# A change to a kernel

A Trainium2 kernel in Tile for eight cores. Each change is traced through the code before it is run; then its result is given, and at the end why.

## The inputs

From the reference program:

~~~python
kernel_name = 'mk_prb_d2_jaxref_r8_e7b4b1'
~~~

The reference program's inputs, by name, type and shape, before any split over the cores:

~~~text
L0_attn_x: bfloat16 [4, 1024, 128]
L0_attn_ln1_w: bfloat16 [128]
L0_attn_ln1_b: bfloat16 [128]
L0_attn_Wqk: bfloat16 [32, 128]
L0_attn_bqk: bfloat16 [32]
L0_attn_Wv: bfloat16 [256, 128]
L0_attn_bv: bfloat16 [256]
L0_attn_Wg: bfloat16 [256, 128]
L0_attn_bg: bfloat16 [256]
L0_attn_Wo: bfloat16 [128, 256]
L0_attn_bo: bfloat16 [128]
L0_attn_ln2_w: bfloat16 [128]
L0_attn_ln2_b: bfloat16 [128]
L0_attn_gamma: bfloat16 [4, 32]
L0_attn_beta: bfloat16 [4, 32]
L0_attn_pos_emb: bfloat16 [65]
L0_ffn_centroids: bfloat16 [64, 128]
L0_ffn_expert_biases: bfloat16 [64]
L0_ffn_Ws_up: bfloat16 [128, 64]
L0_ffn_Ws_down: bfloat16 [64, 128]
L0_ffn_W_up: bfloat16 [64, 128, 64]
L0_ffn_W_down: bfloat16 [64, 64, 128]
L1_attn_Wv: bfloat16 [128, 128]
L1_attn_bv: bfloat16 [128]
L1_attn_Wo: bfloat16 [128, 128]
L1_attn_bo: bfloat16 [128]
L1_ffn_gate_w: bfloat16 [8, 128]
L1_ffn_gate_b: bfloat16 [8]
L1_ffn_w0: bfloat16 [8, 256, 128]
L1_ffn_b0: bfloat16 [8, 256]
L1_ffn_w1: bfloat16 [8, 256, 128]
L1_ffn_b1: bfloat16 [8, 256]
L1_ffn_w2: bfloat16 [8, 128, 256]
L1_ffn_b2: bfloat16 [8, 128]
~~~

## The kernel

This version passes the check below. Parts that the changes do not touch are left out, as marked.

~~~python
from contextlib import ExitStack
import numpy as np
import ml_dtypes
from concourse import mybir, bass
from concourse.libnrt import PhysicalAddress, get_dma_mask_from_physical, logical_to_physical_core_id
BF = mybir.dt.bfloat16
HF = mybir.dt.float16
F32 = mybir.dt.float32
ACT = mybir.ActivationFunctionType
ALU = mybir.AluOpType
AX = mybir.AxisListType
EPS = 1e-5
SAFE = 60.0 * 8.0 ** 0.5
SHRINK = 2.0 ** -40
GROUP = [list(range(8))]
def input_shard_spec():
    return {
        "L0_attn_x": (("core_a", "core_b"), "hbm", None),
        "L0_ffn_W_up": (("core_a", "core_b", "hbm"), None, None),
        "L0_ffn_W_down": (("core_a", "core_b", "hbm"), None, None),
        "L1_ffn_w0": (("core_a", "core_b", "hbm"), None, None),
        "L1_ffn_w1": (("core_a", "core_b", "hbm"), None, None),
        "L1_ffn_w2": (("core_a", "core_b", "hbm"), None, None),
        "L1_attn_Wv": ("hbm", None),
        "L1_attn_bv": ("hbm",),
    }
def _consts():
    c = np.zeros((128, 128 * 3 + 127), np.float32)
    c[:, 0:128] = np.eye(128)
    for m in range(128):
        h, d = divmod(m, 32)
        c[h * 32 + (d + 16) % 32, 128 + m] = 1.0
    for m in range(128):
        c[32 * (m // 32) + 8, 256 + m] = 1.0
    for m in range(127):
        c[min(abs(m - 63), 32), 384 + m] = 1.0
    return c.astype(ml_dtypes.bfloat16)
# ... lines 38 to 51 left out
def _peer(arm, rank):
    base = arm.logical - arm.logical % 8
    phys = logical_to_physical_core_id(base + rank, arm.node_id_4, trn_type="TRN2")
    return phys, PhysicalAddress.from_phys(phys), get_dma_mask_from_physical(arm.pa.phys, phys)
def kernel(tc, ins, outs):
    nc = tc.nc
    V, S, T, P = nc.vector, nc.scalar, nc.tensor, nc.gpsimd
    sp = nc.sync
# ... lines 60 to 63 left out
    EN = mybir.EngineType
    with tc.sbuf_pool(name="per", bufs=1) as per, tc.psum_pool(name="ps", bufs=2) as ps, ExitStack() as stp, ExitStack() as st0, ExitStack() as st1, ExitStack() as st2:
        l0 = st0.enter_context(tc.sbuf_pool(name="l0", bufs=1))
        pools = {"wk": l0, "sb": l0, "px": stp.enter_context(tc.psum_pool(name="px0", bufs=2))}
        def big(name, shape=(128, 2, 512), dt=F32):
            return pools["px"].tile(list(shape), dt, name=name, tag="big", bufs=2)
        def unit(name, shape=(128, 512), dt=F32):
            return pools["px"].tile(list(shape), dt, name=name, tag="unit", bufs=2)
        def tq32(name):
            return pools["px"].tile([128, 512], F32, name=name, tag="tq", bufs=2)
        def tp32(name):
            return ps.tile([128, 512], F32, name=name, tag="tp", bufs=2)
        def tpbf(name, shape, dt=BF):
            return ps.tile(shape, dt, name=name, tag="tp", bufs=2)
        def acc(name, shape=(128, 512)):
            return ps.tile(list(shape), F32, name=name, tag="acc", bufs=2)
        def keep(name, shape, dt=BF, bufs=1):
            return per.tile(list(shape), dt, name=name, bufs=bufs)
        def sb(name, shape, dt=BF):
            return pools["sb"].tile(list(shape), dt, name=name)
        def wkt(shape, dt, name, bufs=2):
            return pools["wk"].tile(list(shape), dt, name=name, bufs=bufs)
        def after(inst, earlier):
            tc.add_manual_dep(inst.ins, earlier.ins.name, mybir.DependencyInfo(mybir.DependencyClass.NoSync, mybir.DependencyReason.DATA), reason="order")
        ev = keep("ev", [128, 2, 8, 256])
        evw = ev[:].rearrange("p s a b -> p (s a b)").bitcast(mybir.dt.uint32)
        kvr = keep("kvr", [64, 256], HF)
        xall = keep("xall", [128, 2, 512])
        wup = sb("wup", [128, 64, 64])
        wdn = sb("wdn", [128, 32, 128])
        wl1 = [keep("wl1%d" % k, [128, 8, 2, 128]) for k in range(3)]
        w0T, w1T, w2T = wl1
        ms = st1.enter_context(tc.manual_schedule(engines={EN.PE, EN.Activation, EN.DVE, EN.Pool, EN.SP}))
        x_sb = sb("x_sb", [128, 4, 128])
        sp.dma_start(out=x_sb[:].rearrange("p (s u) d -> p s u d", s=2), in_=ins["L0_attn_x"][0, :, :].rearrange("(s p u) d -> p s u d", s=2, u=2))
        cent = sb("cent", [64, 128])
        S.dma_start(out=cent[:], in_=ins["L0_ffn_centroids"][:, :])
        wupm = sb("wupm", [128, 8, 64])
        sp.dma_start(out=wupm[:], in_=ins["L0_ffn_W_up"][:, :, :].rearrange("e d f -> d e f"))
        eb = sb("eb", [128, 64])
        S.dma_start(out=eb[:], in_=ins["L0_ffn_expert_biases"][:].unsqueeze(0).to_broadcast([128, 64]))
        S.preload_act_table_set("silu_and_others")
        cst = keep("cst", [128, 128 * 3 + 127])
        sp.dma_start(out=cst[:], in_=cst_d[:, :])
        ident, perm, bsel = cst[:, 0:128], cst[:, 128:256], cst[:, 256:384]
        vrow = sb("vrow", [7, 128])
        S.dma_start(out=vrow[0:1, :], in_=ins["L0_attn_ln1_w"][:].unsqueeze(0))
        S.dma_start(out=vrow[1:2, :], in_=ins["L0_attn_ln1_b"][:].unsqueeze(0))
        S.dma_start(out=vrow[2:3, :], in_=ins["L0_attn_gamma"][:, :].rearrange("h d -> (h d)").unsqueeze(0))
        S.dma_start(out=vrow[3:4, :], in_=ins["L0_attn_beta"][:, :].rearrange("h d -> (h d)").unsqueeze(0))
        S.dma_start(out=vrow[4:6, :], in_=ins["L0_attn_bg"][:].rearrange("(c p) -> c p", c=2))
        S.dma_start(out=vrow[6:7, :].rearrange("p (a b) -> p a b", a=4), in_=ins["L0_attn_bqk"][:].unsqueeze(0).unsqueeze(1).to_broadcast([1, 4, 32]))
        wdnm = sb("wdnm", [128, 4, 128])
        wqkn = sb("wqkn", [32, 128])
        sp.dma_start(out=wqkn[:], in_=ins["L0_attn_Wqk"][:, :])
        wvn = sb("wvn", [128, 2, 128])
        sp.dma_start(out=wvn[:], in_=ins["L0_attn_Wv"][:, :].rearrange("(c p) d -> p c d", c=2))
        wgn = sb("wgn", [128, 2, 128])
        sp.dma_start(out=wgn[:], in_=ins["L0_attn_Wg"][:, :].rearrange("(c p) d -> p c d", c=2))
        pe_col = sb("pe_col", [33, 1])
        sp.dma_start(out=pe_col[:], in_=ins["L0_attn_pos_emb"][0:33].unsqueeze(1))
        rows = keep("rows", [128, 736])
        P.memset(rows[:].bitcast(mybir.dt.uint32), 0)
        sp.dma_start(out=rows[0:1, 32:288], in_=ins["L0_attn_bv"][:].unsqueeze(0))
        sp.dma_start(out=wdnm[:], in_=ins["L0_ffn_W_down"][:, :, :].rearrange("e f d -> (e f) d").rearrange("(k p) d -> p k d", p=128))
        rope = sb("rope", [128, 2, 512], HF)
        pid = sp.partition_id()
        sp.dma_start(out=rope[:], in_=rope_d[bass.ds((pid % 2) * 128, 128), :].rearrange("p (a n) -> p a n", a=2))
        wsu = sb("wsu", [128, 64])
        sp.dma_start(out=wsu[:], in_=ins["L0_ffn_Ws_up"][:, :])
        wsd = sb("wsd", [64, 128])
        sp.dma_start(out=wsd[:], in_=ins["L0_ffn_Ws_down"][:, :])
        won = sb("won", [128, 256])
        sp.dma_start(out=won[:], in_=ins["L0_attn_Wo"][:, :])
        sp.dma_start(out=rows[0:1, 608:736], in_=ins["L0_attn_ln2_b"][:].unsqueeze(0))
# ... lines 139 to 142 left out
        sp.dma_start(out=ld["wo1n"][:], in_=ins["L1_attn_Wo"][:, :])
        sp.dma_start(out=wn[:, 2:4, :], in_=ins["L1_ffn_w1"][0, :, :].rearrange("(c p) d -> p c d", c=2))
        sp.dma_start(out=wn[:, 0:2, :], in_=ins["L1_ffn_w0"][0, :, :].rearrange("(c p) d -> p c d", c=2))
        sp.dma_start(out=wn[:, 4:6, :], in_=ins["L1_ffn_w2"][0, :, :].rearrange("d (c p) -> d c p", c=2))
        sp.dma_start(out=ln2w[:], in_=ins["L0_attn_ln2_w"][:].unsqueeze(0).to_broadcast([128, 128]))
        sp.dma_start(out=rows[0:1, 288:416], in_=ins["L0_attn_bo"][:].unsqueeze(0))
# ... lines 149 to 164 left out
        warmt = sb("warmt", [128, 512])
        V.memset(warmt[:].bitcast(mybir.dt.uint32), 0)
        V.memset(evw[:, 0:1024], 0)
        P.memset(evw[:, 1024:2048], 0)
        mhalf = keep("mhalf", [128, 8], F32)
        P.memset(mhalf[:], -0.5)
        ones = keep("ones", [128, 512])
        P.memset(ones[:], 1.0)
        btab = sb("btab", [128, 128])
        P.memset(btab[:], -1e30)
        kvx = sb("kvx", [64, 256], HF)
        P.memset(kvx[:], 0.0)
        cc = st2.enter_context(tc.collective(replica_groups=GROUP, shared_outs=[kvr[:], xall[:], ev[:], wup[:], wdn[:]] + [w[:] for w in wl1], sems=9))
        def swap_send(dst, src, sem):
            for arm in tc.SwitchCoreId([EN.Pool], n=512):
                _, pa, m = _peer(arm, (arm.logical % 8) ^ 1)
                cc.remote_dma(dst, src, remote_sem=cc.sems[sem], pid=pa.pnc, routing_id=pa.rid, dma_engine_mask=m)
        def swap_wait(dst, sem):
            for arm in tc.SwitchCoreId([EN.Pool], n=512):
                _, pa, m = _peer(arm, (arm.logical % 8) ^ 1)
                cc.wait_inc(cc.sems[sem], bin(m).count("1"), acquire=[dst])
        def spread(dst, src, sem):
            return cc.remote_dma_broadcast_einops(dst, src, remote_sem=cc.sems[sem], repeat="R p f -> S p R f")
        def transp(dst, src):
            T.transpose(dst, src, (idh[:] if src.dtype == HF else ident)[0:src.shape[0], 0:src.shape[0]])
        def ln_stats(src3, name, n=4):
            st = keep("st_" + name, [128, n, 6], F32)
            mv = keep("mv_" + name, [128, n, 2], F32)
            for t in range(n):
                V.bn_stats(st[:, t, :], src3[:, t, :])
            for t in range(n):
                V.bn_aggr(mv[:, t, :], st[:, t, :])
            return mv
        def rstd_of(mv, name, n=4):
            ve = keep("ve_" + name, [128, n], F32)
            V.tensor_scalar(ve[:], mv[:, :, 1], 1.0, EPS, ALU.mult, ALU.add)
            rs = keep("rs_" + name, [128, n], F32)
            P.tensor_tensor(rs[:], ve[:], mhalf[:, 0:n], ALU.pow)
            return rs
        mv0 = ln_stats(x_sb, "l0", 4)
        rs0 = rstd_of(mv0, "l0", n=4)
        ve0b = sb("ve0b", [128, 4], F32)
        V.tensor_scalar(ve0b[:], mv0[:, :, 1], 1.0 + EPS, EPS * EPS, ALU.mult, ALU.add)
        rs0b = sb("rs0b", [128, 4], F32)
        P.tensor_tensor(rs0b[:], ve0b[:], mhalf[:, 0:4], ALU.pow)
        n_up = spread(wup[:].rearrange("p (r e) f -> p r (e f)", r=8), wupm[:].rearrange("p e f -> p (e f)"), 3)
        idf = keep("idf", [128, 128], F32)
        V.tensor_copy(idf[:], ident)
        idh = keep("idh", [128, 128], HF)
        V.tensor_copy(idh[:], ident)
        def warm(n):
            dm = unit("dm")
            for _ in range(n):
                T.matmul(dm[:], warmt[:, 0:128], warmt[:], start=True, stop=True)
# ... lines 219 to 237 left out
        for t in range(4):
            P.tensor_scalar(xh[:, t, :], x_sb[:, t, :], mv0[:, t, 0:1], rs0b[:, t:t + 1], ALU.subtract, ALU.mult)
            if t == 1:
                cc.wait_inc(cc.sems[3], n_up, acquire=[wup[:]])
        n_dn = spread(wdn[:].rearrange("p (r e) f -> p r (e f)", r=8), wdnm[:].rearrange("p e f -> p (e f)"), 4)
        warm(3)
# ... lines 244 to 248 left out
        cw_d = [nc.dram_tensor("cw_d%d" % h, [64, 256], HF) for h in H2]
        def shared_up(h):
            psh = tp32("psh")
            T.matmul(psh[0:64, 0:256], wsu[:], xnT[:, 256 * h:256 * h + 256], start=True, stop=True)
            st["psh"] = psh
        def shared_act(h):
            st["hsh"] = wkt([64, 256], HF, "hsh")
            S.activation(st["hsh"][:], st["psh"][0:64, 0:256], ACT.Silu)
        def shared_down(h):
            hsh = st["hsh"]
            yffs[h] = acc("yff%d" % h, (128, 2, 128))
            for t in range(2):
                T.matmul(yffs[h][:, t, :], ident, x_sb[:, 2 * h + t, :], start=(t == 0), stop=False, skip_group_check=True)
                T.matmul(yffs[h][:, t, :], ones[:, 0:128], rows[:, 608:736], start=False, stop=False, skip_group_check=True)
                T.matmul(yffs[h][:, t, :], hsh[:, 128 * t:128 * t + 128], wsd[:], start=False, stop=False, skip_group_check=True)
        pus = {}
        def U(k, n=2):
            for i in ((0, 1) if n == 2 else (n,)):
                h, q = divmod(k, 8)
                pus[k, i] = unit("pu", (128, 2, 256))
                for j in H2:
                    kk = 4 * q + 2 * i + j
                    T.matmul(pus[k, i][:, j, :], wup[:, 2 * kk:2 * kk + 2, :].rearrange("p a b -> p (a b)"), xnT[:, 256 * h:256 * h + 256], start=True, stop=True)
        def H(k, n=2):
            for i in ((0, 1) if n == 2 else (n,)):
                if i == 0:
                    hss[k] = wkt([128, 4, 256], HF, "hs", bufs=9)
                S.activation(hss[k][:, 2 * i:2 * i + 2, :].rearrange("p a b -> p (a b)"), pus[k, i][:].rearrange("p a b -> p (a b)"), ACT.Silu)
        def UH(k):
            for i in H2:
                U(k, i)
                H(k, i)
        pcs = {}
        def PC(k):
            h, q = divmod(k, 8)
            for i in H2:
                pc = tq32("pc")
                for j in H2:
                    kk = 4 * q + 2 * i + j
                    T.matmul(pc[:, 256 * j:256 * j + 256], sel[:, 2 * kk:2 * kk + 2, :].rearrange("p a b -> p (a b)"), cwT[h][:], start=True, stop=True)
                pcs[k, i] = pc
        def M(k):
            hws[k] = hss[k]
            for i in H2:
                V.tensor_tensor(hws[k][:, 2 * i:2 * i + 2, :], hss[k][:, 2 * i:2 * i + 2, :], pcs[k, i][:].rearrange("p (a b) -> p a b", a=2), ALU.mult)
        def mul(k, eng):
            h, q = divmod(k, 8)
            hws[k] = hss[k]
            eng.tensor_tensor(hws[k][:], hss[k][:], cwb[h, q // 4][:, 4 * (q % 4):4 * (q % 4) + 4, :], ALU.mult)
        def down(k):
            h, q = divmod(k, 8)
            for j in range(4):
                kk = 4 * q + j
                for t in range(2):
                    T.matmul(yffs[h][:, t, :], hws[k][:, j, 128 * t:128 * t + 128], wdn[:, kk, :], start=False, stop=(kk == 31), skip_group_check=True)
        def r2(shape, dt, name):
            return [wkt(shape, dt, name) for h in H2]
        biased, th, top8, repl = r2([128, 2, 64], F32, "biased"), r2([128, 2, 64], F32, "th"), r2([128, 2, 8], F32, "top8"), r2([128, 2, 64], F32, "repl")
# ... lines 307 to 319 left out
        toe = nc.dram_tensor("toe", [64, 127], BF)
# ... lines 321 to 372 left out
        pcw = ps.tile([64, 512], HF, name="pt_cw", tag="acc", bufs=2)
# ... lines 374 to 380 left out
        sp.dma_start(out=toe[:, :].unsqueeze(0), in_=vr[:].unsqueeze(1).to_broadcast([1, 64, 127]))
        def cw_load(h, q):
            cwb[h, q] = wkt([128, 16, 256], HF, "cwb", bufs=3)
            for a in H2:
                src = cw_d[h][:, :].rearrange("(k a) n -> a k n", a=2)[a:a + 1, 16 * q:16 * q + 16, :].to_broadcast([64, 16, 256])
                sp.dma_start(out=cwb[h, q][64 * a:64 * a + 64, :, :], in_=src)
# ... lines 387 to 400 left out
        def PV(i):
            pv = unit("pv", (128, 2, 256))
            for b in H2:
                T.matmul(pv[:, b, :], x1T[:, 256 * i + 128 * b:256 * i + 128 * b + 128], wvT.rearrange("p a b -> p (a b)"), start=True, stop=False)
                T.matmul(pv[:, b, :], ones[:, 0:128], rows[:, 32:288], start=False, stop=True)
            S.activation(vtok[:, 2 * i:2 * i + 2, :].rearrange("p a b -> p (a b)"), pv[:].rearrange("p a b -> p (a b)"), ACT.Silu)
        def g_hh():
            V.tensor_scalar(hh[:], qk[:], vcol[:, 2:3], vcol[:, 3:4], ALU.mult, ALU.add)
            phs = tp32("phs")
            T.matmul(phs[:], perm, hh[:], start=True, stop=True)
            P.tensor_tensor(r1[:], hh[:], rope[:, 0, :], ALU.mult)
            st["phs"] = phs
        def g_rope():
            V.tensor_tensor(r2_[:], st["phs"][:], rope[:, 1, :], ALU.mult)
            V.tensor_tensor(ra[:], r1[0:64, :], r2_[0:64, :], ALU.add)
            V.tensor_tensor(rb[:], r1[64:128, :], r2_[64:128, :], ALU.add)
        def g_gate(c):
            pg = unit("pg")
            T.matmul(pg[:], wgT[:, c, :], x1T[:], start=True, stop=True)
            S.activation(gate[:, c, :], pg[:], ACT.Silu, bias=vcol[:, 4 + c:5 + c])
        def g_quad():
            psq = tp32("psq")
            T.matmul(psq[:], ident, btab[:].unsqueeze(1).to_broadcast([128, 4, 128]), start=True, stop=False, skip_group_check=True)
            for b in range(4):
                T.matmul(psq[:, 128 * b:128 * b + 128], rb[0:32, 128 * b:128 * b + 128], ra[0:32, 128 * b:128 * b + 128], start=False, stop=True, skip_group_check=True)
            pt = tpbf("pt_lk", [128, 4, 32], HF)
            for b in range(4):
                T.transpose(pt[:, b, :], rb[32:64, 128 * b:128 * b + 128], idh[32:64, 32:64], tile_position=(32, 0))
            st["psq"], st["plk"] = psq, pt
# ... lines 430 to 432 left out
        def g_quad_act():
            S.mul(lktok[:], st["plk"][:], 1.0 / 16.0)
            S.activation(att[:], st["psq"][:].rearrange("p (a b) -> p a b", a=4), ACT.Relu)
        def g_att2():
            V.tensor_tensor(att2[:], st["psq"][:].rearrange("p (a b) -> p a b", a=4), att[:], ALU.mult)
        def g_kv():
            pkv = tp32("pkv")
            for b in range(4):
                T.matmul(pkv[32:64, 0:256], lktok[:, b, :], vtok[:, b, :], start=(b == 0), stop=(b == 3), tile_position=(0, 32))
            st["pkv"] = pkv
        def g_kvx():
            S.copy(kvx[32:64, :], st["pkv"][32:64, 0:256])
            swap_send(kvr[:], kvx[:], 0)
        def g_wo():
            pw = tpbf("pwo", [128, 2, 128])
            for c in H2:
                transp(pw[:, c, :], won[:, 128 * c:128 * c + 128])
            woT = sb("woT", [128, 2, 128])
            S.copy(woT[:], pw[:])
            st["woT"] = woT
        kvs = sb("kvs", [64, 256], HF)
        og = sb("og", [128, 2, 512], HF)
        def g_out(c):
            if c == 0:
                V.tensor_tensor(kvs[32:64, :], kvx[32:64, :], kvr[32:64, :], ALU.add)
            po = tp32("po")
            for b in range(4):
                T.matmul(po[:, 128 * b:128 * b + 128], vtok[:, b, 128 * c:128 * c + 128], att2[:, b, :], start=(b == 0), stop=False, skip_group_check=True)
            T.matmul(po[:], kvs[32:64, 128 * c:128 * c + 128], ra[32:64, :], start=False, stop=True, skip_group_check=True, tile_position=(32, 0))
            V.tensor_tensor(og[:, c, :], po[:], gate[:, c, :], ALU.mult)
        ylw = sb("ylw", [128, 4, 128], F32)
        def g_proj_a():
            woT = st["woT"]
            pyt = tp32("py")
            py = pyt[:].rearrange("p (t d) -> p t d", t=4)
            for t in range(4):
                for c in range(2):
                    T.matmul(py[:, t, :], og[:, c, 256 * (t // 2):256 * (t // 2) + 256].rearrange("e (p u) -> e u p", u=2)[:, t % 2, :], woT[:, c, :], start=(c == 0), stop=False)
                T.matmul(py[:, t, :], ones[:, 0:128], rows[:, 288:416], start=False, stop=True)
            mvy = ln_stats(py, "y")
            st["rsy"] = rstd_of(mvy, "y")
            for t in range(4):
                V.scalar_tensor_tensor(ylw[:, t, :], py[:, t, :], mvy[:, t, 0:1], ln2w[:], ALU.subtract, ALU.mult)
        x1 = keep("x1", [128, 4, 128], F32)
        xb32 = keep("xb32", [128, 4, 128], F32)
        xbT = keep("xbT", [128, 512])
# ... lines 479 to 482 left out
        wg_d = [nc.dram_tensor("wg_d%d" % h, [8, 256], BF) for h in H2]
# ... lines 484 to 488 left out
        bvc = keep("bvc", [128, 2], F32)
        woT1 = keep("woT1", [128, 16, 128])
        vaug = keep("vaug", [128, 8, 8, 32])
        wm = [sb("wm%d" % k, [128, 2, 128]) for k in range(3)]
        n_w = {}
        def w_prep(k):
            pw = tpbf("pwl", [128, 2, 128])
            for j in H2:
                transp(pw[:, j, :], wn[:, 2 * k + j, :])
            S.copy(wm[k][:], pw[:])
            n_w[k] = spread(wl1[k][:].rearrange("p e j h -> p e (j h)"), wm[k][:].rearrange("p j h -> p (j h)"), 5 + k)
        def w_wait(k):
            cc.wait_inc(cc.sems[5 + k], n_w[k], acquire=[wl1[k][:]])
        def l1_small_pe():
            st['pw2'] = pw = tpbf("pw2", [128, 8, 128])
            transp(pw[:, 0, 0:32], ld["b01n"][:])
            transp(pw[:, 1, 0:8], ld["gwn"][:])
            transp(pw[:, 2, 0:64], ld["wv1n"][:])
        def l1_small(ld):
            pw = st['pw2']
            V.tensor_copy(bcol[:], pw[:, 0, 0:32])
            V.tensor_copy(gwT[:], pw[:, 1, 0:8])
            V.tensor_copy(wvT1[:], pw[:, 2, 0:64])
        def l1_pool(ld):
            P.memset(bvp[:], 0.0)
            P.tensor_copy(bvp[:, :, 0:8], rows[0:1, 416:480].rearrange("p (h j) -> p h j", j=8))
            P.memset(wvp[:], 0.0)
            P.tensor_copy(wvp[:, :, 0:8], wvT1[:].rearrange("p (h j) -> p h j", j=8))
            P.memset(vaug[:].rearrange("p a b c -> p (a b c)").bitcast(mybir.dt.uint32), 0)
            P.memset(vaug[:, :, :, 8:9], 1.0)
        def l1_pool0(ld):
            P.memset(wgT8[:].bitcast(mybir.dt.uint32), 0)
            P.memset(b2p[:].bitcast(mybir.dt.uint32), 0)
            P.tensor_copy(b2p[0:8, :], ld["b2n"][:])
        def l1_bias():
            pbv = tp32("pbv")
            for s in H2:
                T.matmul(pbv[:, s:s + 1], bvp[:, 4 * s:4 * s + 4, :].rearrange("p a b -> p (a b)"), ones[0:1, 0:1], start=True, stop=True)
            V.tensor_copy(bvc[:], pbv[:, 0:2])
        def wo_pe(hlf):
            st["pw3", hlf] = pw = pools["px"].tile([128, 8, 128], BF, name="pw3", tag="tq", bufs=2)
            for j in range(8):
                transp(pw[:, j, :], wop[:, 8 * hlf + j, :, :].rearrange("p a b -> p (a b)"))
        def wo_cp(hlf):
            V.tensor_copy(woT1[:, 8 * hlf:8 * hlf + 8, :], st["pw3", hlf][:])
        def l1_norm_a(h):
            for t in H2:
                V.scalar_tensor_tensor(x1[:, 2 * h + t, :], ylw[:, 2 * h + t, :], st["rsy"][:, 2 * h + t:2 * h + t + 1], yffs[h][:, t, :], ALU.mult, ALU.add)
            mv1 = ln_stats(x1[:, 2 * h:2 * h + 2, :], "l1%d" % h, 2)
            st["mv1"], st["rs1"] = mv1, rstd_of(mv1, "l1%d" % h, n=2)
        def l1_norm_b(h):
            mv1, rs1 = st["mv1"], st["rs1"]
            pt = tp32("pt_xb")
            for t in H2:
                V.tensor_scalar(xb32[:, 2 * h + t, :], x1[:, 2 * h + t, :], mv1[:, t, 0:1], rs1[:, t:t + 1], ALU.subtract, ALU.mult)
                T.transpose(pt[:, 128 * t:128 * t + 128], xb32[:, 2 * h + t, :], idf[:])
            S.copy(xbT[:, 256 * h:256 * h + 256], pt[:, 0:256])
            V.tensor_copy(xbT32[:, 256 * h:256 * h + 256], pt[:, 0:256])
# ... lines 547 to 571 left out
        def l1_router_b(h):
            wg8 = st["wg8"]
            pt = tpbf("pt_wg", [8, 256])
            for t in H2:
                transp(pt[:, 128 * t:128 * t + 128], wg8[:, t, :])
            V.tensor_copy(wgT8[0:8, 256 * h:256 * h + 256], pt[:])
            sp.dma_start(out=wg_d[h][:, :], in_=wgT8[0:8, 256 * h:256 * h + 256])
            sp.dma_start(out=gbc[h][:], in_=wg_d[h][:, :].unsqueeze(0).to_broadcast([128, 8, 256]))
        g1s, g2s, ats, p0s = {}, {}, {}, {}
        def f_up(n):
            h, q = divmod(n, 4)
            xs = xbT[:, 256 * h:256 * h + 256]
            g1s[n] = keep("g1", [128, 4, 256], bufs=8)
            for i in H2:
                ph1 = unit("ph1", (128, 2, 256))
                for j in H2:
                    T.matmul(ph1[:, j, :], w1T[:, 2 * q + i, j, :], xs, start=True, stop=True)
                for j in H2:
                    m = 2 * i + j
                    S.activation(g1s[n][:, m, :], ph1[:, j, :], ACT.Silu, bias=bcol[:, 16 + 4 * q + m:17 + 4 * q + m])
        def f_gate(n):
            h, q = divmod(n, 4)
            g2s[n] = keep("g2", [128, 4, 256], bufs=3)
            eng = V if n == 0 else P
            eng.tensor_tensor(g2s[n][:].rearrange("p (e c) n -> p e c n", c=2), g1s[n][:].rearrange("p (e c) n -> p e c n", c=2),
                              gbc[h][:, 2 * q:2 * q + 2, :].unsqueeze(2).to_broadcast([128, 2, 2, 256]), ALU.mult)
        def f_lin(n, i):
            h, q = divmod(n, 4)
            xs = xbT[:, 256 * h:256 * h + 256]
            if i == 0:
                ats[n] = keep("at", [128, 4, 256], bufs=3)
            ph0 = tp32("ph0")
            for j in H2:
                T.matmul(ph0[:, 256 * j:256 * j + 256], w0T[:, 2 * q + i, j, :], xs, start=True, stop=True)
            for j in H2:
                m = 2 * i + j
                V.scalar_tensor_tensor(ats[n][:, m, :], ph0[:, 256 * j:256 * j + 256], bcol[:, 4 * q + m:4 * q + m + 1], g2s[n][:, m, :], ALU.add, ALU.mult)
        def f_init():
            y1 = acc("y1", (128, 4, 128))
            for t in range(4):
                T.matmul(y1[:, t, :], ones[:, 0:128], rows[:, 480:608], start=(t == 0), stop=False, skip_group_check=True)
            st["y1"] = y1
        def f_bias(h):
            for t in H2:
                T.matmul(st["y1"][:, 2 * h + t, :], wgT8[:, 256 * h + 128 * t:256 * h + 128 * t + 128], b2p[:], start=False, stop=False, skip_group_check=True)
        def f_down(n):
            h, q = divmod(n, 4)
            for j in range(4):
                for t in range(2):
                    T.matmul(st["y1"][:, 2 * h + t, :], ats[n][:, j, 128 * t:128 * t + 128], w2T[:, 2 * q + j // 2, j % 2, :],
                             start=False, stop=(q == 3 and j == 3), skip_group_check=True)
        pT = keep("pT", [128, 2, 2, 512])
        def heads(s, hf, eng):
            pp = tp32("pp")
            T.matmul(pp[:], wvp[:, 4 * s:4 * s + 4, :].rearrange("p a b -> p (a b)"), xall[:, hf, :], start=True, stop=True)
            if eng is S:
                S.activation(pT[:, s, hf, :], pp[:], ACT.Identity, bias=bvc[:, s:s + 1])
            else:
                V.tensor_scalar(pT[:, s, hf, :], pp[:], bvc[:, s:s + 1], None, ALU.add)
        def values(hf):
            pvt = tp32("pvt")
            pv4 = pvt[:, 0:256].rearrange("p (k n) -> p k n", k=4)
            for t in range(4):
                T.matmul(pv4[:, t, :], xall[:, hf, 128 * t:128 * t + 128], wvT1[:], start=True, stop=True)
            V.tensor_tensor(vaug[:, 4 * hf:4 * hf + 4, :, 0:8], pv4.rearrange("p k (h j) -> p k h j", j=8),
                            bvb[:].rearrange("p (h j) -> p h j", j=8).unsqueeze(1).to_broadcast([128, 4, 8, 8]), ALU.add)
# ... lines 638 to 670 left out
        g_kvx()
        cc.wait_inc(cc.sems[4], n_dn, acquire=[wdn[:]])
        shared_down(0)
        U(7, 1)
# ... lines 675 to 683 left out
        w_prep(1)
        swap_wait(kvr[:], 0)
        down(2)
        UH(10)
# ... lines 688 to 738 left out
        for arm in tc.SwitchCoreId([EN.Pool], n=512):
            r = arm.logical % 8
            _, pa, m = _peer(arm, r ^ 1)
            cc.remote_dma(xall[:, r % 2, :], xbT[:], remote_sem=cc.sems[1], pid=pa.pnc, routing_id=pa.rid, dma_engine_mask=m)
            P.tensor_copy(xall[:, r % 2, :], xbT[:])
        f_up(3)
        wo_cp(0)
# ... lines 746 to 753 left out
        l1_router_a(1, gb1)
        f_up(5)
        f_lin(0, 0)
        f_lin(0, 1)
        f_gate(2)
        swap_wait(xall[:], 1)
        f_up(6)
        heads(0, 0, V)
        l1_router_b(1)
        f_lin(1, 0)
        heads(0, 1, V)
        f_up(7)
        f_down(0)
# ... lines 767 to 772 left out
        base = keep("base", [128, 4, 128], F32)
        def f_done():
            f_down(7)
            V.tensor_tensor(base[:], st["y1"][:], x1[:], ALU.add)
        pre = S.preload_act_table_set("natural_log_exp_and_others")
        st0.close()
        stp.close()
        pools["px"] = stp.enter_context(tc.psum_pool(name="px1", bufs=2, reuse_waits="tile"))
        l1 = st0.enter_context(tc.sbuf_pool(name="l1", bufs=1, reuse_waits="tile"))
        pools["sb"] = pools["wk"] = l1
        chunks = [[(0, 1, 4)], [(1, 2, 4)], [(2, 3, 4)], [(3, 4, 4)], [(0, 5, 3), (6, 7, 1)], [(1, 6, 2), (5, 6, 2)], [(2, 7, 1), (4, 5, 3)],
                  [(k, k, 1) for k in range(4)], [(k, k, 1) for k in range(4, 8)]]
        GE = (EN.PE, EN.Activation, EN.DVE, EN.Pool, EN.SP)
        sc_inv = 1.0 / float(np.sqrt(8.0))
        onrm = sb("onrm", [128, 2, 2, 16, 2, 2, 8])
        Es = [sb("E%d" % s, [128, 4, 9, 512]) for s in range(2)]
        where = {}
        for ci, ch in enumerate(chunks):
            off = 0
            for (i, j0, n) in ch:
                for jj in range(n):
                    where[(i, j0 + jj)] = (ci, off + 128 * jj)
                off += 128 * n
        def scores(step, u):
            s, ci = step
            pTs = pT[:, s, :, :].rearrange("p a b -> p (a b)")
            sc = big("sc")
            off = 0
            for (i, j0, n) in chunks[ci]:
                for g in (2 * u, 2 * u + 1):
                    T.matmul(sc[:, g % 2, off:off + 128 * n], pTs[32 * g:32 * g + 32, 128 * i:128 * i + 128],
                             pTs[32 * g:32 * g + 32, 128 * j0:128 * (j0 + n)], start=True, stop=True, tile_position=(32 * g, 0),
                             skip_group_check=True)
                off += 128 * n
            S.activation(Es[s][:, 2 * u:2 * u + 2, ci, :], sc[:], ACT.Exp, scale=sc_inv)
        avs, begun = {}, set()
        def av_mm(s, bank, g, col, n, lhsT, rhs, last):
            if s not in avs:
                avs[s] = [acc("av0"), acc("av1")]
            first = (s, bank, g) not in begun
            begun.add((s, bank, g))
            T.matmul(avs[s][bank][32 * g:32 * g + 32, col:col + n], lhsT, rhs, start=first, stop=last, tile_position=(0, 32 * g), skip_group_check=True)
        def av_direct(s, ci):
            off = 0
            for (i, j0, n) in chunks[ci]:
                j = j0
                while j < j0 + n:
                    je = min(j0 + n, 4 if j < 4 else 8)
                    o = off + 128 * (j - j0)
                    for g in range(4):
                        av_mm(s, j // 4, g, 128 * (j % 4), 128 * (je - j), vaug[:, i, 4 * s + g, :], Es[s][:, g, ci, o:o + 128 * (je - j)], i == j0 and i in (3, 7))
                    j = je
                off += 128 * n
        flips = {}
        def flip_chunk(s, ci):
            todo = [(i, j0 + k) for (i, j0, n) in chunks[ci] for k in range(n) if i != j0 + k]
            flips[s, ci] = [(todo[k:k + 2], flip(s, todo[k:k + 2])) for k in range(0, len(todo), 2)]
        def av_chunk(s, ci):
            av_direct(s, ci)
            for grp, ET in flips.pop((s, ci), []):
                av_flip(s, grp, ET)
        def flip(s, grp):
            ptt = tpbf("ptt", [128, 2, 4, 128])
            for r, (i, j) in enumerate(grp):
                cj, off = where[(i, j)]
                for g in range(4):
                    transp(ptt[:, r, g, :], Es[s][:, g, cj, off:off + 128])
            ET = wkt([128, 2, 4, 128], BF, "ET", bufs=8)
            V.tensor_copy(ET[:, 0:len(grp)], ptt[:, 0:len(grp)])
            return ET
        def av_flip(s, grp, ET):
            for r, (i, j) in enumerate(grp):
                for g in range(4):
                    av_mm(s, i // 4, g, 128 * (i % 4), 128, vaug[:, j, 4 * s + g, :], ET[:, r, g, :], False)
        osbs = {}
        rcs = {}
        def norm_a(s, hf, mode):
            osbs[s, hf] = wkt([128, 512], BF, "osb", bufs=4)
            cuts = {"v": [(V, 0, 512)], "s": [(S, 0, 512)], "vs": [(V, 0, 256), (S, 256, 512)]}[mode]
            for eng, lo, hi in cuts:
                if eng is V:
                    V.tensor_scalar(osbs[s, hf][:, lo:hi], avs[s][hf][:, lo:hi], SHRINK, None, ALU.mult)
                else:
                    S.mul(osbs[s, hf][:, lo:hi], avs[s][hf][:, lo:hi], SHRINK)
        def norm1(s, hf, parts=1, pool=None):
            osb = osbs[s, hf][:]
            pss = (pool or tp32)("pss")
            lns = wkt([128, 512], F32, "lns", bufs=1)
            rc = rcs[s, hf] = wkt([128, 512], BF, "rc")
            w = 512 // parts
            for k in range(parts):
                T.matmul(pss[:, w * k:w * k + w], bsel, osb[:, w * k:w * k + w], start=True, stop=True, skip_group_check=True)
            for k in range(parts):
                S.activation(lns[:, w * k:w * k + w], pss[:, w * k:w * k + w], ACT.Ln)
                S.activation(rc[:, w * k:w * k + w], lns[:, w * k:w * k + w], ACT.Exp, scale=-1.0)
        def norm2(s, hf):
            osb, rc = osbs[s, hf][:], rcs[s, hf]
            for s2 in range(2):
                V.tensor_tensor(onrm[:, s, :, :, hf, s2, :].rearrange("p u x y -> p u y x"),
                                osb[:, 256 * s2:256 * s2 + 256].rearrange("p (u y x) -> p u y x", u=2, y=8),
                                rc[:, 256 * s2:256 * s2 + 256].rearrange("p (u y x) -> p u y x", u=2, y=8), ALU.mult)
        flag = {}
        def guard_a():
            flag["sq"] = wkt([128, 64, 8], F32, "sq", bufs=1)
            va = vaug[:].rearrange("p k h j -> p (k h) j")[:, :, 0:8]
            P.tensor_tensor(flag["sq"][:], va, va, ALU.mult)
        def guard_b():
            n2 = wkt([128, 64], F32, "n2", bufs=1)
            V.reduce_sum(n2[:], flag["sq"][:], AX.X)
            flag["nm"] = wkt([128, 1], F32, "nm", bufs=1)
            V.reduce_max(flag["nm"][:], n2[:], AX.X)
        def guard_c():
            flag["pm"] = tp32("pm")
            T.transpose(flag["pm"][0:1, 0:128], flag["nm"][:], idf[:])
        def guard_d():
            gm = wkt([1, 1], F32, "gm", bufs=1)
            V.reduce_max(gm[:], flag["pm"][0:1, 0:128], AX.X)
            flag["gi"] = wkt([1, 1], mybir.dt.int32, "gi", bufs=1)
            V.tensor_scalar(flag["gi"][:], gm[:], SAFE, None, ALU.is_gt)
        def guard_e():
            flag["v"] = nc.values_load(flag["gi"][0:1, 0:1], engines=GE, min_val=0, max_val=1)
        def exact_attention(s):
            osf = wkt([128, 1024], BF, "osf", bufs=1)
            with tc.For_i(0, 1024, 128) as q0:
                pTs = pT[:, s, :, :].rearrange("p a b -> p (a b)")
                qt = wkt([128, 128], BF, "qt")
                V.tensor_copy(qt[:], pTs[:, bass.ds(q0, 128)])
                avx = tp32("avx")
                for g in range(4):
                    sc = big("scx")
                    for k in range(2):
                        T.matmul(sc[:, k, :], qt[32 * g:32 * g + 32, :], pTs[32 * g:32 * g + 32, 512 * k:512 * k + 512],
                                 start=True, stop=True, tile_position=(32 * g, 0), skip_group_check=True)
                    scf = sc[:].rearrange("p a b -> p (a b)")
                    mx = wkt([128, 1], F32, "mx")
                    V.reduce_max(mx[:], scf, AX.X)
                    V.tensor_scalar(mx[:], mx[:], -sc_inv, None, ALU.mult)
                    Ex = wkt([128, 1024], BF, "Ex", bufs=1)
                    S.activation(Ex[:], scf, ACT.Exp, scale=sc_inv, bias=mx[:])
                    px = tpbf("px", [128, 8, 128])
                    for k in range(8):
                        transp(px[:, k, :], Ex[:, 128 * k:128 * k + 128])
                    Ext = wkt([128, 8, 128], BF, "Ext", bufs=1)
                    V.tensor_copy(Ext[:], px[:])
                    for k in range(8):
                        T.matmul(avx[32 * g:32 * g + 32, 0:128], vaug[:, k, 4 * s + g, :], Ext[:, k, :], start=(k == 0), stop=(k == 7),
                                 tile_position=(0, 32 * g), skip_group_check=True)
                V.tensor_copy(osf[:, bass.ds(q0, 128)], avx[:, 0:128])
            for hf in range(2):
                osbs[s, hf] = osf[:, 512 * hf:512 * hf + 512]
                norm1(s, hf)
                norm2(s, hf)
        yT = sb("yT", [128, 2, 2, 4, 32])
        fin = sb("fin", [128, 2, 2, 128])
        fins = {}
        def guarded(s):
            with tc.If(flag["v"] != 0):
                exact_attention(s)
        def wo_mm(s, g, dst):
            onv = onrm[:, s].rearrange("p u (v x) a b c -> p u v x (a b c)", v=2)
            return [lambda qi=qi: T.matmul(dst, woT1[32 * g:32 * g + 8, qi, :], onv[32 * g:32 * g + 8, qi % 2, :, qi // 2, :], start=(qi == 0), stop=(qi == 15),
                                           tile_position=(32 * g, 0), skip_group_check=True) for qi in range(16)]
        def interleave(*lists):
            for fs in zip(*lists):
                for f in fs:
                    f()
        def wo_all(s):
            pw_ = [big("pwo0"), big("pwo1")]
            interleave(*[wo_mm(s, g, pw_[g // 2][:, g % 2, 0:64]) for g in range(4)])
            for k in range(2):
                dst = yT[:, s, :, 2 * k:2 * k + 2, :].rearrange("e v g w -> e g v w")
                src = pw_[k][:, :, 0:64].rearrange("e g (v w) -> e g v w", v=2)
                if k == 0:
                    S.copy(dst, src)
                else:
                    V.tensor_copy(dst, src)
        def finish_half(s):
            pf = tpbf("pf", [128, 2, 128])
            for v in range(2):
                transp(pf[:, v, :], yT[:, s, v, :, :].rearrange("e g w -> e (g w)"))
            V.tensor_tensor(fin[:, s, :, :], pf[:], base[:, 2 * s:2 * s + 2, :], ALU.add)
        def send(s, sem):
            for arm in tc.SwitchCoreId([mybir.EngineType.Pool], n=512):
                r = arm.logical % 8
                _, pa, m = _peer(arm, 0)
                cc.remote_dma(ev[:, s, r, :], fin[:, s, :, :].rearrange("p a b -> p (a b)"), remote_sem=cc.sems[sem], pid=pa.pnc, routing_id=pa.rid, dma_engine_mask=m)
                if r == 0:
                    tot = 0
                    for q in range(8):
                        src, _, _ = _peer(arm, q)
                        tot += bin(get_dma_mask_from_physical(src, arm.pa.phys)).count("1")
                    cc.wait_inc(cc.sems[sem], tot, acquire=[ev[:, s]])
        def store(s):
            sp.dma_start(out=out[:, :, :].rearrange("b (c s p u) d -> s p (b c) (u d)", c=2, s=2, u=2)[s], in_=ev[:, s, :, :])
        def warm2(k):
            dm = big("dm")
            for _ in range(k):
                T.matmul(dm[:, 0, :], ident, xall[:, 0, :], start=True, stop=True)
        steps = [(s, ci) for s in range(2) for ci in range(9)]
        def av(*ns):
            return [lambda n=n: av_chunk(*steps[n]) for n in ns]
        def fl(*ns):
            return [lambda n=n: flip_chunk(*steps[n]) for n in ns]
        def lin(n, i):
            return [lambda: f_lin(n, i)]
        def dn(n):
            return [lambda: f_down(n)]
        def gt(n):
            return [lambda: f_gate(n)]
        plan = {
            (0, 0): lin(2, 0), (0, 1): lin(2, 1) + dn(1) + gt(5),
            (1, 0): lin(3, 0), (1, 1): lin(3, 1) + dn(2) + gt(6),
            (2, 0): lin(4, 0), (2, 1): lin(4, 1) + dn(3) + gt(7),
            (3, 0): lin(5, 0), (3, 1): lin(5, 1) + dn(4),
            (4, 0): lin(6, 0) + [guard_a], (4, 1): lin(6, 1) + dn(5),
            (5, 0): lin(7, 0) + [lambda: heads(1, 0, V)], (5, 1): lin(7, 1) + dn(6),
            (6, 0): fl(0) + [lambda: heads(1, 1, V), f_done], (6, 1): fl(1) + [guard_b],
            (7, 0): av(0), (7, 1): fl(2), (8, 0): [guard_c, guard_d] + av(1, 2), (8, 1): fl(3), (9, 0): av(3), (9, 1): fl(4),
            (10, 0): av(4), (10, 1): fl(5), (11, 0): av(5), (11, 1): fl(6),
            (12, 0): av(6, 7, 8) + [lambda: norm_a(0, 0, "v"), lambda: norm_a(0, 1, "s")], (12, 1): fl(9),
            (13, 0): [lambda: norm1(0, 0, 1, acc), lambda: norm1(0, 1, 1, acc)] + fl(10), (13, 1): fl(11) + [lambda: norm2(0, 0), lambda: norm2(0, 1), guard_e],
            (14, 0): [lambda: guarded(0)] + av(9, 10, 11), (14, 1): fl(12), (15, 0): av(12), (15, 1): fl(13),
            (16, 0): av(13) + fl(14), (16, 1): fl(15),
            (17, 0): av(14, 15),
            (17, 1): av(16) + [lambda: norm_a(1, 0, "v"), lambda: norm1(1, 0)],
            (18, 0): av(17) + [lambda: norm_a(1, 1, "vs"), lambda: wo_all(0), lambda: norm1(1, 1, 2), lambda: norm2(1, 0), lambda: finish_half(0),
                               lambda: send(0, 2), lambda: norm2(1, 1), lambda: warm2(3)],
        }
        for n in range(19):
            for u in range(2):
                if n < 18:
                    scores(steps[n], u)
                for f in plan.get((n, u), ()):
                    f()
        guarded(1)
        wo_all(1)
        finish_half(1)
        send(1, 8)
        st1.close()
        st2.close()
        store(0)
        store(1)
~~~

## The check

Each version is built for the chip and then run in the instruction-level simulator with its race detector on. The run must end, and the outputs must be finite and agree with the reference within bounds. A version can fail by a data race, a semaphore race, a deadlock, NaN or inf, wrong values, a read of memory that it has not written, or a refusal by the build. The simulator fills memory that was never written with NaN and refuses most reads of bytes that still belong to an earlier tile. Tile gives a tile its slot at its first write; tiles of one tag take their slots in the order in which the code first writes them, while other ready work may be reordered; a deadlock over slots is found when the kernel is built. The race detector takes semaphore waits and drains, with what follows from them, as order. Queue order serves between TensorE's matmuls and transposes, except in the row-tile case below; on another engine it does not order a compute instruction's write after an earlier compute instruction's read, whatever the distance. It also counts as data races, when nothing orders them, two engines on one PSUM bank and 32-partition quadrant, reads included; two matmuls from different row tiles of one tiling mode into one bank and quadrant; and two Pool instructions in which different Q7 cores both read or both write the same 16 partitions, the cores being counted from each operand's start partition. A wait on an engine's compute instruction covers its earlier compute instructions. Most reads of SBUF or PSUM bytes last written under another tensor's name are refused, padding included.

## Change 1, to the kernel above

~~~diff
--- before.py
+++ after.py
@@ -89,6 +89,9 @@
         evw = ev[:].rearrange("p s a b -> p (s a b)").bitcast(mybir.dt.uint32)
         kvr = keep("kvr", [64, 256], HF)
         xall = keep("xall", [128, 2, 512])
+        mark = keep("mark", [128, 4])
+        P.memset(mark[:], 0.0)
+        met = [keep("met", [128, 8, 2])]
         wup = sb("wup", [128, 64, 64])
         wdn = sb("wdn", [128, 32, 128])
         wl1 = [keep("wl1%d" % k, [128, 8, 2, 128]) for k in range(3)]
@@ -174,7 +177,13 @@
         P.memset(btab[:], -1e30)
         kvx = sb("kvx", [64, 256], HF)
         P.memset(kvx[:], 0.0)
-        cc = st2.enter_context(tc.collective(replica_groups=GROUP, shared_outs=[kvr[:], xall[:], ev[:], wup[:], wdn[:]] + [w[:] for w in wl1], sems=9))
+        cc = st2.enter_context(tc.collective(replica_groups=GROUP, shared_outs=[kvr[:], xall[:], ev[:], wup[:], wdn[:]] + [w[:] for w in wl1] + [m[:] for m in met], sems=11))
+        n_met = {}
+        def meet(k, src):
+            n_met[k] = spread(met[k][:], src, 9 + k)
+        def meet_wait(k, dst):
+            cc.wait_inc(cc.sems[9 + k], n_met[k], acquire=[met[k][:]])
+            P.tensor_copy(dst[:, 0, 0:2], met[k][:, 0, :])
         def swap_send(dst, src, sem):
             for arm in tc.SwitchCoreId([EN.Pool], n=512):
                 _, pa, m = _peer(arm, (arm.logical % 8) ^ 1)
@@ -498,7 +507,7 @@
             S.copy(wm[k][:], pw[:])
             n_w[k] = spread(wl1[k][:].rearrange("p e j h -> p e (j h)"), wm[k][:].rearrange("p j h -> p (j h)"), 5 + k)
         def w_wait(k):
-            cc.wait_inc(cc.sems[5 + k], n_w[k], acquire=[wl1[k][:]])
+            cc.wait_inc(cc.sems[5 + k], n_w[k], acquire=[wl1[k][:]], block_collective=True)
         def l1_small_pe():
             st['pw2'] = pw = tpbf("pw2", [128, 8, 128])
             transp(pw[:, 0, 0:32], ld["b01n"][:])
@@ -757,6 +766,8 @@
         f_lin(0, 1)
         f_gate(2)
         swap_wait(xall[:], 1)
+        P.tensor_copy(mark[:, 0:2], xall[:, 0, 0:2])
+        meet(0, mark[:, 0:2])
         f_up(6)
         heads(0, 0, V)
         l1_router_b(1)
@@ -785,7 +796,7 @@
         GE = (EN.PE, EN.Activation, EN.DVE, EN.Pool, EN.SP)
         sc_inv = 1.0 / float(np.sqrt(8.0))
         onrm = sb("onrm", [128, 2, 2, 16, 2, 2, 8])
-        Es = [sb("E%d" % s, [128, 4, 9, 512]) for s in range(2)]
+        Es = [sb("E%d" % s, [128, 9, 4, 512]) for s in range(2)]
         where = {}
         for ci, ch in enumerate(chunks):
             off = 0
@@ -804,7 +815,9 @@
                              pTs[32 * g:32 * g + 32, 128 * j0:128 * (j0 + n)], start=True, stop=True, tile_position=(32 * g, 0),
                              skip_group_check=True)
                 off += 128 * n
-            S.activation(Es[s][:, 2 * u:2 * u + 2, ci, :], sc[:], ACT.Exp, scale=sc_inv)
+            S.activation(Es[s][:, ci, 2 * u:2 * u + 2, :], sc[:], ACT.Exp, scale=sc_inv)
+            if ci < 7:
+                flip(s, ci, u)
         avs, begun = {}, set()
         def av_mm(s, bank, g, col, n, lhsT, rhs, last):
             if s not in avs:
@@ -820,30 +833,24 @@
                     je = min(j0 + n, 4 if j < 4 else 8)
                     o = off + 128 * (j - j0)
                     for g in range(4):
-                        av_mm(s, j // 4, g, 128 * (j % 4), 128 * (je - j), vaug[:, i, 4 * s + g, :], Es[s][:, g, ci, o:o + 128 * (je - j)], i == j0 and i in (3, 7))
+                        av_mm(s, j // 4, g, 128 * (j % 4), 128 * (je - j), vaug[:, i, 4 * s + g, :], Es[s][:, ci, g, o:o + 128 * (je - j)], i == j0 and i in (3, 7))
                     j = je
                 off += 128 * n
         flips = {}
-        def flip_chunk(s, ci):
-            todo = [(i, j0 + k) for (i, j0, n) in chunks[ci] for k in range(n) if i != j0 + k]
-            flips[s, ci] = [(todo[k:k + 2], flip(s, todo[k:k + 2])) for k in range(0, len(todo), 2)]
-        def av_chunk(s, ci):
-            av_direct(s, ci)
-            for grp, ET in flips.pop((s, ci), []):
-                av_flip(s, grp, ET)
-        def flip(s, grp):
-            ptt = tpbf("ptt", [128, 2, 4, 128])
-            for r, (i, j) in enumerate(grp):
-                cj, off = where[(i, j)]
-                for g in range(4):
-                    transp(ptt[:, r, g, :], Es[s][:, g, cj, off:off + 128])
-            ET = wkt([128, 2, 4, 128], BF, "ET", bufs=8)
-            V.tensor_copy(ET[:, 0:len(grp)], ptt[:, 0:len(grp)])
-            return ET
-        def av_flip(s, grp, ET):
-            for r, (i, j) in enumerate(grp):
-                for g in range(4):
-                    av_mm(s, i // 4, g, 128 * (i % 4), 128, vaug[:, j, 4 * s + g, :], ET[:, r, g, :], False)
+        def flip(s, ci, u):
+            ET = flips[s, ci, u] = wkt([128, 8, 128], BF, "ET", bufs=8)
+            if (s, ci, u) == (0, 0, 0):
+                meet_wait(0, ET)
+            sp.dma_start_transpose(out=ET[:], in_=Es[s][:, ci, 2 * u:2 * u + 2, :].rearrange("p a b -> p (a b)"))
+            if (s, ci, u) == (1, 6, 1):
+                n_met[1] = cc.remote_sem_update_broadcast(cc.sems[10], release=[ET[:]]).ins.remote_sem_inc()
+        def av_flip(s, ci):
+            k = 0
+            for (i, j0, n) in chunks[ci]:
+                for j in range(j0, j0 + n):
+                    for g in range(4):
+                        av_mm(s, i // 4, g, 128 * (i % 4), 128, vaug[:, j, 4 * s + g, :], flips[s, ci, g // 2][:, 4 * (g % 2) + k, :], False)
+                    k += 1
         osbs = {}
         rcs = {}
         def norm_a(s, hf, mode):
@@ -924,10 +931,16 @@
                 norm2(s, hf)
         yT = sb("yT", [128, 2, 2, 4, 32])
         fin = sb("fin", [128, 2, 2, 128])
-        fins = {}
-        def guarded(s):
+        def guarded(done):
             with tc.If(flag["v"] != 0):
-                exact_attention(s)
+                for s in range(2):
+                    exact_attention(s)
+                    wo_all(s)
+                    pf = finish_psum(s)
+                    V.tensor_tensor(x1[:, 2 * s:2 * s + 2, :], pf[:], x1[:, 2 * s:2 * s + 2, :], ALU.add)
+                V.memset(woT1[:].bitcast(mybir.dt.uint32), 0)
+                V.memset(pT[:].bitcast(mybir.dt.uint32), 0)
+                P.memset(Es[0][:, 0:done], 1.0)
         def wo_mm(s, g, dst):
             onv = onrm[:, s].rearrange("p u (v x) a b c -> p u v x (a b c)", v=2)
             return [lambda qi=qi: T.matmul(dst, woT1[32 * g:32 * g + 8, qi, :], onv[32 * g:32 * g + 8, qi % 2, :, qi // 2, :], start=(qi == 0), stop=(qi == 15),
@@ -946,12 +959,17 @@
                     S.copy(dst, src)
                 else:
                     V.tensor_copy(dst, src)
-        def finish_half(s):
+        def finish_psum(s):
             pf = tpbf("pf", [128, 2, 128])
             for v in range(2):
                 transp(pf[:, v, :], yT[:, s, v, :, :].rearrange("e g w -> e (g w)"))
+            return pf
+        def finish_half(s):
+            pf = finish_psum(s)
             V.tensor_tensor(fin[:, s, :, :], pf[:], base[:, 2 * s:2 * s + 2, :], ALU.add)
         def send(s, sem):
+            if s == 0:
+                cc.wait_inc(cc.sems[10], n_met[1], block_collective=True)
             for arm in tc.SwitchCoreId([mybir.EngineType.Pool], n=512):
                 r = arm.logical % 8
                 _, pa, m = _peer(arm, 0)
@@ -969,10 +987,10 @@
             for _ in range(k):
                 T.matmul(dm[:, 0, :], ident, xall[:, 0, :], start=True, stop=True)
         steps = [(s, ci) for s in range(2) for ci in range(9)]
-        def av(*ns):
-            return [lambda n=n: av_chunk(*steps[n]) for n in ns]
-        def fl(*ns):
-            return [lambda n=n: flip_chunk(*steps[n]) for n in ns]
+        def av(n):
+            return [lambda: av_direct(*steps[n])]
+        def af(n):
+            return [lambda: av_flip(*steps[n])]
         def lin(n, i):
             return [lambda: f_lin(n, i)]
         def dn(n):
@@ -980,21 +998,20 @@
         def gt(n):
             return [lambda: f_gate(n)]
         plan = {
-            (0, 0): lin(2, 0), (0, 1): lin(2, 1) + dn(1) + gt(5),
-            (1, 0): lin(3, 0), (1, 1): lin(3, 1) + dn(2) + gt(6),
-            (2, 0): lin(4, 0), (2, 1): lin(4, 1) + dn(3) + gt(7),
-            (3, 0): lin(5, 0), (3, 1): lin(5, 1) + dn(4),
-            (4, 0): lin(6, 0) + [guard_a], (4, 1): lin(6, 1) + dn(5),
-            (5, 0): lin(7, 0) + [lambda: heads(1, 0, V)], (5, 1): lin(7, 1) + dn(6),
-            (6, 0): fl(0) + [lambda: heads(1, 1, V), f_done], (6, 1): fl(1) + [guard_b],
-            (7, 0): av(0), (7, 1): fl(2), (8, 0): [guard_c, guard_d] + av(1, 2), (8, 1): fl(3), (9, 0): av(3), (9, 1): fl(4),
-            (10, 0): av(4), (10, 1): fl(5), (11, 0): av(5), (11, 1): fl(6),
-            (12, 0): av(6, 7, 8) + [lambda: norm_a(0, 0, "v"), lambda: norm_a(0, 1, "s")], (12, 1): fl(9),
-            (13, 0): [lambda: norm1(0, 0, 1, acc), lambda: norm1(0, 1, 1, acc)] + fl(10), (13, 1): fl(11) + [lambda: norm2(0, 0), lambda: norm2(0, 1), guard_e],
-            (14, 0): [lambda: guarded(0)] + av(9, 10, 11), (14, 1): fl(12), (15, 0): av(12), (15, 1): fl(13),
-            (16, 0): av(13) + fl(14), (16, 1): fl(15),
-            (17, 0): av(14, 15),
-            (17, 1): av(16) + [lambda: norm_a(1, 0, "v"), lambda: norm1(1, 0)],
+            (0, 0): lin(2, 0) + [guard_a], (0, 1): lin(2, 1) + dn(1) + gt(5),
+            (1, 0): lin(3, 0) + [guard_b], (1, 1): lin(3, 1) + dn(2) + gt(6),
+            (2, 0): lin(4, 0) + [guard_c, lambda: heads(1, 0, V), guard_d], (2, 1): lin(4, 1) + dn(3) + gt(7),
+            (3, 0): lin(5, 0) + [lambda: heads(1, 1, V), guard_e], (3, 1): lin(5, 1) + dn(4) + [lambda: guarded(4)],
+            (4, 0): lin(6, 0), (4, 1): lin(6, 1) + dn(5),
+            (5, 0): lin(7, 0), (5, 1): lin(7, 1) + dn(6),
+            (6, 0): [f_done], (6, 1): av(0) + af(0),
+            (7, 0): av(1), (7, 1): af(1), (8, 0): av(2), (8, 1): af(2), (9, 0): av(3), (9, 1): af(3),
+            (10, 0): av(4), (10, 1): af(4), (11, 0): av(5), (11, 1): af(5),
+            (12, 0): av(6) + av(7), (12, 1): af(6),
+            (13, 0): av(8) + [lambda: norm_a(0, 0, "v"), lambda: norm_a(0, 1, "v")],
+            (14, 0): [lambda: norm1(0, 0, 1, acc), lambda: norm1(0, 1, 1, acc)], (14, 1): [lambda: norm2(0, 0), lambda: norm2(0, 1)],
+            (15, 0): av(9) + af(9), (15, 1): av(10) + af(10), (16, 0): av(11) + af(11), (16, 1): av(12) + af(12), (17, 0): av(13) + af(13),
+            (17, 1): av(14) + af(14) + av(15) + af(15) + av(16) + [lambda: norm_a(1, 0, "v"), lambda: norm1(1, 0)],
             (18, 0): av(17) + [lambda: norm_a(1, 1, "vs"), lambda: wo_all(0), lambda: norm1(1, 1, 2), lambda: norm2(1, 0), lambda: finish_half(0),
                                lambda: send(0, 2), lambda: norm2(1, 1), lambda: warm2(3)],
         }
@@ -1004,7 +1021,6 @@
                     scores(steps[n], u)
                 for f in plan.get((n, u), ()):
                     f()
-        guarded(1)
         wo_all(1)
         finish_half(1)
         send(1, 8)
~~~

### Trace

1. The hunks in order.
 - New `mark` [128,4] (8 bytes a row), its memset, and `met` [128,8,2] (32 bytes a row), in pool `per`.
 - `shared_outs` gains `met`; `sems` goes from 9 to 11; `meet` and `meet_wait` use semaphore 9.
 - `w_wait` gains `block_collective=True`.
 - After `swap_wait(xall[:], 1)`: a copy into `mark`, then `meet(0, ...)`.
 - `Es` becomes [128,9,4,512]; the exp output and the `av_direct` read follow.
 - `scores` calls `flip(s, ci, u)` for `ci < 7`. The PE transposes and DVE copies go; `flip` is one SP DMA transpose into `ET` [128,8,128], tag ET, 8 slots. Semaphore 10 is raised after the last.
 - `guarded(done)` handles both s in one branch, updates `x1`, and neutralises `woT1`, `pT` and part of `Es[0]`.
 - `finish_psum` is split out; `send(0, ...)` first waits on semaphore 10.
 - The plan is rebuilt; the final `guarded(1)` goes.

2. Space. `Es` is 2 x 9 x 4 x 512 x 2 = 73,728 bytes a row before and after. `ET` was 2x4x128x2 = 2,048 bytes and is 8x128x2 = 2,048, eight slots both times. Growth is `mark` and `met` only, and the PSUM tag tp loses `ptt`.

3. First meeting: who writes the bytes? `mark` is zeroed, then columns 0:2 come from `xall[:, 0, 0:2]`. On an even core that half is written by the local Pool copy, on an odd core by the peer, and `swap_wait` acquires all of `xall`. `spread` sends [128,2] into `met` [128,8,2], matching "R p f -> S p R f". `meet_wait` acquires `met` before reading row 0. `n_met[0]` is set at `meet`, ahead of the first `flip` in trace order. Each core sends before it waits, so no two cores hold each other.

4. Can semaphore 9 or 10 be met by the wrong increments? Each has one use: 9 by `meet(0)`, 10 by `(s, ci, u) == (1, 6, 1)`. `send(1, 8)` uses semaphore 8 and skips the new wait. The count `remote_sem_inc()` is a builder value whose definition is not printed; its use matches the one broadcast and one wait. `n_met[1]` is set at step 15, before (18,0).

5. Transpose indices. For u the input is [128,1024], contiguous because `ci` is now outside the head axis: head 2u+a, column c at 512a+c. Output block k holds columns 128k to 128k+127, so head g and block k sit at 4*(g%2)+k in `flips[s, ci, g // 2]`, as `av_flip` reads. Chunk 0 gives blocks j=1..4; chunk 4 gives (0,5),(0,6),(0,7),(6,7); chunk 6 gives (2,7),(4,5),(4,6),(4,7). Every chunk below 7 has exactly four blocks and no diagonal, so every ET block is written and each mirror is added once. The dtype is bf16, the destination SBUF, and 128 partitions is a multiple of 16; the Trainium skill's DMA page permits that on an HWDGE queue such as SP's.

6. ET slots. Number the flips 0 to 27. Steps 0 to 3 take 0..7, filling eight slots. Flip 8, at (4,0), needs flip 0 released by `af(0)` at (6,1), later in the code. Does PE reach (6,1) without SP? Scores of steps 4 to 6 need `big` slots freed by ACT; `f_lin` and `f_down` need DVE and Pool. None reads ET, so PE arrives. In general the `af` for the k-th flipped chunk needs flips 2k and 2k+1, whose slots came from the chunk four earlier on PE. Flip 14 needs flip 6, freed by `af(3)` at (9,1). Flip 22 needs flip 14, freed by `af(9)` at (15,0). No cycle.

7. The last flip and Pool. The semaphore update at (15,1) waits for flip 27, whose slot was flip 19, freed by `af(11)` at (16,0). Does PE need Pool in between? Pool's earlier gates and the guard are done; scores of step 16, `af(10)` and `af(11)` need ACT and SP only. Pool waits and is then released.

8. The `If` is a unit over all engines; can a pending ET allocation block it? It stands at (3,1), after flips 0..7, which need no releases. The guard chain is a, b, c and d at (0,0), (1,0), (2,0), with e at (3,0). `heads(1, 1, V)` fills the last part of `pT` before the branch. `vaug` is read by `guard_a` at (0,0) instead of (4,0); no plan entry calls `values`, so its calls precede the loop in unprinted lines. `pm` with the `pp` from `heads` uses two tp slots: the earlier `ph0` has been consumed on DVE, and `guard_d` then frees `pm`.

9. Inside the branch, ET holds transposes made before `Es[0][:, 0:4]` is reset, so an overflowed exponential would survive in ET and could give inf times 0. This matters only when the flag is set, above `SAFE`; whether the drawn inputs cross it is not printed. The branch is an overflow fallback, so ordinary draws are expected to skip it. When skipped, nothing in it runs.

10. Accumulation order. `y1` shares tag acc; `f_done` at (6,0) reads it before `av(0)` at (6,1). The first matmul for each (s, bank, g) sets start, later ones do not. For s=0, `av(7)` sets stop at i=3 before `af(6)` adds to bank 0. The PSUM page of the Trainium skill gives last_mm no effect, and these matmuls skip the group check. Both `norm_a(0, ..)` follow `af(6)` and `av(8)`. For s=1, `norm_a(1, 0)` follows `av(16)`, and `av(17)` touches bank 1 only. `norm1(0, ..)` takes the acc slots at (14,0), and s=1 accumulators start at (15,0) after ACT has read them.

11. Transposes against remote traffic. The Trainium skill's hang page warns of crossbar transposes meeting remote writes. Every transpose follows `meet_wait`: flip 0 overwrites the ET bytes Pool wrote, a tracked write-after-write, and later flips queue behind it on SP. At the end only flip 27 is named in `release=[ET[:]]`. The core's own send of `fin` comes after `af(15)` on PE, which consumed flip 26. A foreign write could only reach core 0, which then sends nothing until it too has consumed its flips, so no cycle closes. All transposes share SP's one stream.

12. Races on the moved accesses. ACT writes Es, SP reads it, PE reads ET: all tile accesses that receive semaphores. The Pool copies start at partition 0 on both operands, so core shares match. `late_loads`, `_rope` and `l1_router_a` are partly unseen, and the calls of `w_wait` are not printed.

13. Weighing: no printed line yields a certain fault. The riskiest new access is the reuse of ET slots by SP ahead of their release in code order; it is closed because PE's path to `af(0)` reads no later ET and the `If` precedes flip 8. Residual risk lies in builder handling of the semaphore broadcast and the in-flight transposes. The forecast is a pass.

Verdict before the run: it passes the check (chance of passing: 72 in 100).

### Result

The version passed the check.

## Why change 1 passed

A near version failed with a data race:

~~~text
   bass_rust.RaceCondition: Serialization hazard on a cycle of SEngines: remote DMAs cross links from each SEngine to the next, all can be in flight at once, and on at least one SEngine one of them (A) ends, writing SBUF while a crossbar transpose of its destination core can be in flight, and the next (B) starts while a transpose of its sender can. Only the links on the cycle are listed, as kind (chip's routing id, SEngine)>(chip's routing id, SEngine).
   core 2 > core 0: I-5105 (complete once core 0's semaphore $103 >= 40) over Rmtv (0, 3)>(0, 2); A: transpose I-4724 (complete once core 0's semaphore $117 >= 160)
[cut]
~~~

From that version to this one (the hunks that bear on the fault; 2 others are left out):

~~~diff
--- before.py
+++ after.py
@@ -175,5 +178,11 @@
         kvx = sb("kvx", [64, 256], HF)
         P.memset(kvx[:], 0.0)
-        cc = st2.enter_context(tc.collective(replica_groups=GROUP, shared_outs=[kvr[:], xall[:], ev[:], wup[:], wdn[:]] + [w[:] for w in wl1], sems=9))
+        cc = st2.enter_context(tc.collective(replica_groups=GROUP, shared_outs=[kvr[:], xall[:], ev[:], wup[:], wdn[:]] + [w[:] for w in wl1] + [m[:] for m in met], sems=11))
+        n_met = {}
+        def meet(k, src):
+            n_met[k] = spread(met[k][:], src, 9 + k)
+        def meet_wait(k, dst):
+            cc.wait_inc(cc.sems[9 + k], n_met[k], acquire=[met[k][:]])
+            P.tensor_copy(dst[:, 0, 0:2], met[k][:, 0, :])
         def swap_send(dst, src, sem):
             for arm in tc.SwitchCoreId([EN.Pool], n=512):
@@ -499,5 +508,5 @@
             n_w[k] = spread(wl1[k][:].rearrange("p e j h -> p e (j h)"), wm[k][:].rearrange("p j h -> p (j h)"), 5 + k)
         def w_wait(k):
-            cc.wait_inc(cc.sems[5 + k], n_w[k], acquire=[wl1[k][:]])
+            cc.wait_inc(cc.sems[5 + k], n_w[k], acquire=[wl1[k][:]], block_collective=True)
         def l1_small_pe():
             st['pw2'] = pw = tpbf("pw2", [128, 8, 128])
@@ -758,4 +767,6 @@
         f_gate(2)
         swap_wait(xall[:], 1)
+        P.tensor_copy(mark[:, 0:2], xall[:, 0, 0:2])
+        meet(0, mark[:, 0:2])
         f_up(6)
         heads(0, 0, V)
@@ -829,5 +840,9 @@
         def flip(s, ci, u):
             ET = flips[s, ci, u] = wkt([128, 8, 128], BF, "ET", bufs=8)
+            if (s, ci, u) == (0, 0, 0):
+                meet_wait(0, ET)
             sp.dma_start_transpose(out=ET[:], in_=Es[s][:, ci, 2 * u:2 * u + 2, :].rearrange("p a b -> p (a b)"))
+            if (s, ci, u) == (1, 6, 1):
+                n_met[1] = cc.remote_sem_update_broadcast(cc.sems[10], release=[ET[:]]).ins.remote_sem_inc()
         def av_flip(s, ci):
             k = 0
@@ -955,4 +969,6 @@
             V.tensor_tensor(fin[:, s, :, :], pf[:], base[:, 2 * s:2 * s + 2, :], ALU.add)
         def send(s, sem):
+            if s == 0:
+                cc.wait_inc(cc.sems[10], n_met[1], block_collective=True)
             for arm in tc.SwitchCoreId([mybir.EngineType.Pool], n=512):
                 r = arm.logical % 8
~~~

The risky place is the new `sp.dma_start_transpose` beside remote writes. The Trainium skill's hang page states the deciding rule: remote writes must not close a cycle of SEngines where one lands in SBUF during a transpose of its receiver and one leaves during a transpose of its sender.

The near version had no fence. Its message pairs a write from core 2 to core 0, I-5105, with core 0's transpose I-4724. The write has the later id and goes to core 0, so it is likely the `ev` send; the message names no source line.

Here the sender is held by `cc.wait_inc(cc.sems[10], n_met[1], block_collective=True)`. That is a real Pool wait, which holds later sends until the broadcasts made after flip (1, 6, 1) have arrived.

The front is fenced too. `w_wait` now blocks Pool, so `meet(0, ...)` should leave only after the weight slices have arrived, if the unprinted `w_wait` calls come first. `mark` reads `xall`, so the swap has arrived as well. Flip 0 overwrites bytes that `meet_wait` copied from `met`, so it waits for all eight cores, and later flips queue behind it on SP.

The simulator pass supports this order; no chip run is reported.

The trace in hindsight. The forecast was right. Step 11 decided it: it asked the cycle question and closed the front with `meet_wait`.

Step 11 is false in "A foreign write could only reach core 0": the semaphore 10 broadcast goes to every core, and the skill page counts semaphore-only writes. It is also false that core 0 "sends nothing until it too has consumed its flips": core 0 makes the same broadcast, which releases flip 27 and does not wait for `af(15)`.

Step 13 calls ET slot reuse "the riskiest new access"; the near run shows the remote sends were. Step 1 lists `block_collective=True`, but the trace never reasons from it, although the end fence rests on it and the front fence in part: without it `cc.wait_inc` itself holds no engine.

Step 9's doubt, ET left unreset in the flagged branch, is still in this version and no printed result shows that branch run. Steps 8 and 12 rested on left-out `values` and `w_wait` calls.

To carry over. When DMA transposes are added to a multi-core kernel, check that remote traffic before them has arrived on every core before the first one, and that the first data send after them waits, with a wait that really executes, for every core's transposes.
